# A change to a kernel

A Trainium2 kernel in raw Bass. Each change is traced through the code before it is run; then its result is given, and at the end why.

## The inputs

From the reference program:

~~~python
kernel_name = 'mk_pixart_seq_d4_seqx_r8_3ad432'
~~~

The reference program's inputs, by name, type and shape:

~~~text
x: float32 [128, 64, 128]
cond_1024: float32 [128, 128]
ctx_1024: float32 [128, 64, 128]
mask_BxS2_bf0: bool [128, 64]
L0_xcond_ln_gamma: float32 [128]
L0_xcond_ln_beta: float32 [128]
L0_xcond_Wq: float32 [128, 128]
L0_xcond_Wk: float32 [128, 128]
L0_xcond_Wv: float32 [128, 128]
L0_xcond_router_W: float32 [384, 3]
L0_xcond_router_b: float32 [3]
L0_xcond_e_w1: float32 [3, 384, 256]
L0_xcond_e_b1: float32 [3, 256]
L0_xcond_e_w2: float32 [3, 256, 128]
L0_xcond_e_b2: float32 [3, 128]
L0_xcond_gate_w1: float32 [384, 128]
L0_xcond_gate_b1: float32 [128]
L0_xcond_gate_w2: float32 [128, 128]
L0_xcond_gate_b2: float32 [128]
L0_xcond_out_w: float32 [128, 128]
L0_xcond_out_b: float32 [128]
L1_xcond_ada_w: float32 [128, 768]
L1_xcond_ada_b: float32 [768]
L1_xcond_qkv_w: float32 [128, 384]
L1_xcond_qkv_b: float32 [384]
L1_xcond_sa_proj_w: float32 [128, 128]
L1_xcond_sa_proj_b: float32 [128]
L1_xcond_q_w: float32 [128, 128]
L1_xcond_q_b: float32 [128]
L1_xcond_kv_w: float32 [128, 256]
L1_xcond_kv_b: float32 [256]
L1_xcond_ca_proj_w: float32 [128, 128]
L1_xcond_ca_proj_b: float32 [128]
L1_xcond_fc1_w: float32 [128, 512]
L1_xcond_fc1_b: float32 [512]
L1_xcond_fc2_w: float32 [512, 128]
L1_xcond_fc2_b: float32 [128]
L2_xcond_W_mod: float32 [128, 768]
L2_xcond_b_mod: float32 [768]
L2_xcond_W_qkv: float32 [128, 384]
L2_xcond_b_qkv: float32 [384]
L2_xcond_W_proj: float32 [128, 128]
L2_xcond_b_proj: float32 [128]
L2_xcond_W_qc: float32 [128, 128]
L2_xcond_b_qc: float32 [128]
L2_xcond_W_kvc: float32 [128, 256]
L2_xcond_b_kvc: float32 [256]
L2_xcond_W_cproj: float32 [128, 128]
L2_xcond_b_cproj: float32 [128]
L2_xcond_W_mlp1: float32 [128, 512]
L2_xcond_b_mlp1: float32 [512]
L2_xcond_W_mlp2: float32 [512, 128]
L2_xcond_b_mlp2: float32 [128]
L3_xcond_ln1_w: float32 [256, 128]
L3_xcond_ln1_b: float32 [256]
L3_xcond_ln2_w: float32 [256, 128]
L3_xcond_ln2_b: float32 [256]
L3_xcond_ln3_w: float32 [256, 128]
L3_xcond_ln3_b: float32 [256]
L3_xcond_qkv_w: float32 [384, 128]
L3_xcond_sa_out_w: float32 [128, 128]
L3_xcond_q_w: float32 [128, 128]
L3_xcond_k_w: float32 [128, 128]
L3_xcond_v_w: float32 [128, 128]
L3_xcond_ca_out_w: float32 [128, 128]
L3_xcond_ffn_w1: float32 [512, 128]
L3_xcond_ffn_b1: float32 [512]
L3_xcond_ffn_w2: float32 [128, 512]
L3_xcond_ffn_b2: float32 [128]
~~~

## The kernel

This version passes the check below. Parts that the changes do not touch are left out, as marked.

~~~python
from contextlib import ExitStack
import concourse.bass as bass
import numpy as np
from concourse import mybir
F32 = mybir.dt.float32
U8 = mybir.dt.uint8
ALU = mybir.AluOpType
ACT = mybir.ActivationFunctionType
AX_X = mybir.AxisListType.X
D = 128
S = 64
B = 128
GB = 4
T = GB * S
NG = B // GB
NS = 4
ROUNDS = 8
GI = NS * ROUNDS
# ... lines 19 to 25 stand in the diff
EXP_TABLE, SILU_TABLE, GELU_TABLE, TANH_TABLE = range(4)
TT = T // 128
NH = 16
HD = D // NH
RG = 4
JH = NH // RG
HP = NH // 2
PV = 2 * HD
FC = 4
NE = 3
# ... lines 36 to 43 stand in the diff
for _name, _n in [("L0_xcond_ln_gamma", 1), ("L0_xcond_ln_beta", 1), ("L0_xcond_e_b1", 6), ("L0_xcond_e_b2", 3),
                  ("L0_xcond_gate_b1", 1), ("L0_xcond_gate_b2", 1), ("L0_xcond_out_b", 1),
                  ("L1_xcond_ada_b", 6), ("L1_xcond_qkv_b", 3), ("L1_xcond_sa_proj_b", 1), ("L1_xcond_q_b", 1),
                  ("L1_xcond_kv_b", 2), ("L1_xcond_ca_proj_b", 1), ("L1_xcond_fc1_b", 4), ("L1_xcond_fc2_b", 1),
# ... lines 48 to 53 left out
K_ID, K_COS, K_SIN, K_EPS, K_ONE = 0, 128, 192, 256, 258
# ... lines 55 to 76 left out
        self.found, self.count, self.sem = {}, {}, {}
    def start(self, sems):
        self.sem = sems
        self.count = {e: 0 for e in sems}
    def tick(self, engine, *names):
        self.count[engine] += 1
        for n in names:
            assert n not in self.found, n
            self.found[n] = (engine, self.count[engine])
        return self.sem[engine], 1
    def done(self, *name):
        engine, value = self.known.get(name, ("pe", 1))
        return self.sem[engine], value
class Piece:
    def __init__(self, name, engine, cost, emit, after, takes, gives, table, lag):
        self.name, self.engine, self.cost, self.emit = name, engine, cost, emit
        self.after, self.takes, self.gives, self.table, self.lag = after, takes, gives, table, lag
# ... lines 94 to 96 left out
        self.where, self.before, self.begin = {}, {}, {}
        ends, starts = {}, {}
        free = {e: 0.0 for e in self.order}
        bank_free, holder = [0.0] * BANKS, [None] * BANKS
        table = EXP_TABLE
        ready, waiting, next_of, left = [], {}, {}, {}
# ... lines 103 to 160 left out
        for _, n in takes:
# ... lines 162 to 168 left out
def build(nc, io, known):
    st = Steps(known)
    tick, done = st.tick, st.done
    with ExitStack() as ctx:
        def sb(name, shape, dt=F32):
            return ctx.enter_context(nc.sbuf_tensor(name, shape, dt))
        def sem(name):
            return ctx.enter_context(nc.semaphore(name))
        pair = [ctx.enter_context(nc.psum_tensor(f"pair{i}", [128, 1024], F32)) for i in range(BANKS // 2)]
        bank = [pair[i // 2][:, i % 2 * 512:i % 2 * 512 + 512] for i in range(BANKS)]
# ... lines 179 to 184 left out
        w0e1 = sb("w0e1", [128, NE, 3, 2 * D])
        w0e2 = sb("w0e2", [128, NE, 2, D])
        w0g1, w0g2, w0o = sb("w0g1", [128, 3, D]), sb("w0g2", [128, D]), sb("w0o", [128, D])
        w1 = {n: sb("w1" + n, [128, k, D]) for n, k in (("qkv", 3), ("proj", 1), ("q", 1), ("kv", 2), ("cproj", 1), ("fc1", 4), ("fc2", 4))}
        w2 = {n: sb("w2" + n, [128, k, D]) for n, k in (("qkv", 3), ("proj", 1), ("q", 1), ("kv", 2), ("cproj", 1), ("fc1", 4), ("fc2", 4))}
        w3 = {n: sb("w3" + n, [128, k, D]) for n, k in (("qkv", 3), ("proj", 1), ("q", 1), ("kv", 2), ("cproj", 1), ("fc1", 4), ("fc2", 4), ("rot", 4))}
        table = sb("table", [128, NM, B])
# ... lines 192 to 194 left out
        class Group:
            def __init__(self, n):
                self.n, self.stream = n, n % NS
                def own(name, shape, dt=F32):
                    key = f"{name}{self.stream}"
                    if key not in buffers:
                        buffers[key] = sb(key, shape, dt)
                    return buffers[key]
                self.x = own(f"x{n // NS % 2}_", [128, TT, D])
                self.ctx, self.cT = own("ctx", [128, TT, D]), own("cT", [128, T])
                self.stats, self.mv, self.rstd = own("stats", [128, 2, TT, 6]), own("mv", [128, 2, TT, 2]), own("rstd", [128, 2, TT])
                self.pd = own("pd", [128, TT, 128])
                self.pr = own("pr", [TT * NE, 128])
# ... lines 208 to 218 stand in the diff
                self.pT = halves[:, 1, :].rearrange("k (p h q) -> k p h q", p=2, q=128)
                self.hid = self.wide[:, 0:6, :]
                self.tmp = self.wide[:, 8:12, :]
# ... lines 222 to 227 stand in the diff
        spare = G1.wide[:].rearrange("p c t -> p (c t)").rearrange("p (c n) -> p c n", n=D)
        for i, w in enumerate((w1, w2, w3)):
            w["mod"] = spare[:, 6 * i:6 * i + 6, :]
        ident = konst[:, K_ID:K_ID + 128]
# ... lines 232 to 239 stand in the diff
        dve_done = sem("dve_steps_done")
        stored = [sem(f"group_stored_{n}") for n in range(NS)]
        x_loaded = [sem(f"next_x_loaded_{n}") for n in range(NS)]
# ... lines 243 to 258 stand in the diff
        out_rows = io["out"].rearrange("b s d -> (b s) d")
        def token_rows(rows, n):
            return rows[n * T:(n + 1) * T, :].rearrange("(t p) d -> p t d", p=128)
        def vector_in(name):
# ... lines 263 to 267 left out
        def chunks_in(t, name, rows=1):
            v = io[name]
            dst = t[:, :, :] if len(t.shape) == 3 else t[:, :]
# ... lines 271 to 300 left out
        at = 0
        for name, w, a, n in turned:
            v = io[name]
            src = v.rearrange("p (c n) -> p c n", n=D) if w == "fc2" else v.rearrange("(c p) n -> p c n", p=128)
            straight.append((stage[:, at:at + n, :], src))
            at += n
        seq_mask = io["mask_BxS2_bf0"].rearrange("(p b) k -> b p k", b=2)
        for b2 in range(2):
            straight.append((mask8[64 * b2:64 * b2 + 64], seq_mask[b2:b2 + 1].broadcast_to((64, B // 2, S))))
        vectors = [vector_in(n) for n in COLS]
# ... lines 311 to 322 stand in the diff
            (w1, "L1_xcond_", "kv_b", "ca_proj_b"), (w2, "L2_xcond_", "b_kvc", "b_cproj"))]
        fold = groups[2].wide[:].rearrange("p c t -> p (c t)").rearrange("p (c n) -> p c n", n=D)
        turn_in = [w0q[:], w0k[:], w0v[:]] + [w0e2[:, e, c, :] for e in range(NE) for c in range(2)]
# ... lines 326 to 333 left out
        with nc.Block() as block:
            @block.sync
            def _(sp):
# ... lines 337 to 343 left out
                sp.wait_ge(first_in, 32 * NS)
                sp.wait_ge(*done("route seq"))
                with nc.allow_non_contiguous_dma("router rows by sequence parity"):
                    sp.dma_start(route_dram.rearrange("b p e -> p b e"), route_seq[:]).then_inc(route_out, 16)
                sp.wait_ge(route_out, 16)
# ... lines 349 to 354 stand in the diff
                    pe.wait_ge(*done("folded", n - 3))
                b = bank[4 + n % 3][:, 0:dst.shape[-1]]
                ins = pe.transpose(b, w, ident) if rhs is None else pe.matmul(b, w, rhs, start=True, stop=True)
                ins.then_inc(*tick("pe", ("fold product", n)))
            @block.tensor
            def _(pe):
                pe.wait_ge(loaded, 16 * (n_sp + n_act))
                pe.wait_ge(*done("router pad"))
                pe.transpose(bank[7][:, 0:B], visits[NS].x[:, 0, :], ident).then_inc(*tick("pe", ("cond",)))
                for n, (w, i) in enumerate(blocks):
                    if n >= 4:
                        pe.wait_ge(*done("turned", n - 4))
                    pe.transpose(bank[n % 4][:, 0:D], stage[:, n, :], ident).then_inc(*tick("pe", ("turn", n)))
                    if n < len(folds):
                        pe_fold(pe, n)
                pe.wait_ge(*done("silu cond"))
                pe.matmul(bank[7][:, 16:20], condT, w0r[:, 2, :], start=True, stop=True)
                for n, (w, v, _) in enumerate(passed):
# ... lines 373 to 382 stand in the diff
                    ins = pe.matmul(bank[7][:, (n + 1) * D:(n + 2) * D], col(name).broadcast_to((128, 128)), ident, start=True, stop=True)
                ins.then_inc(*tick("pe", ("bias rows",)))
            @block.scalar
            def _(act):
                with nc.allow_non_contiguous_dma("per-feature vectors"):
                    for dst, src in vectors:
                        act.dma_start(dst, src).then_inc(loaded, 16)
                act.wait_ge(*done("condT"))
                act.activation(silT, condT, ACT.Silu).then_inc(*tick("act", ("silu cond",)))
# ... lines 392 to 397 left out
            def _(dve):
# ... lines 399 to 413 left out
                for n, (w, i) in enumerate(rot_of):
                    src = w3[w][:, i, :].rearrange("p (h t d) -> p h t d", h=RG, t=2)
                    dst = w3["rot"][:, n, :].rearrange("p (h t d) -> p h t d", h=RG, t=2)
                    dve.tensor_scalar(dst[:, :, 0, :], src[:, :, 1, :], -1.0, None, ALU.mult)
                    dve.tensor_copy(dst[:, :, 1, :], src[:, :, 0, :])
                dve.wait_ge(*done("passed"))
                for n, (_, _, b) in enumerate(passed):
                    ins = dve.tensor_tensor(b, b, bank[7][:, 2 * n:2 * n + 1], ALU.add)
# ... lines 422 to 432 stand in the diff
        st.start(sems)
        def claim(pe, name):
            for other in plan.before[name]:
                pe.wait_ge(*done("free", other))
            return tile(name)
        def tile(name):
            return bank[plan.where[name]]
# ... lines 440 to 444 left out
        def pe_turn_in(pe, G):
# ... lines 446 to 448 left out
            for t in range(TT):
                ins = pe.transpose(b[:, t * 128:(t + 1) * 128], G.ctx[:, t, :], ident)
            ins.then_inc(*tick("pe", ("mm", (G.n, "in"))))
        def pe_product(pe, name, pairs):
            b = claim(pe, name)
            for i, (w, m) in enumerate(pairs):
                ins = pe.matmul(b[0:w.shape[-1], 0:T], w, m, start=(i == 0), stop=(i == len(pairs) - 1))
            ins.then_inc(*tick("pe", ("mm", name)))
        def pe_token_product(pe, name, pairs):
            b = claim(pe, name)
# ... lines 459 to 469 stand in the diff
            for n, pairs in enumerate(products):
                for i, (w, m) in enumerate(pairs):
                    ins = pe.matmul(b[:, n * T:(n + 1) * T], w, m, start=(i == 0), stop=(i == len(pairs) - 1))
            ins.then_inc(*tick("pe", ("mm", name)))
        def pe_values(pe, G, tag, src, w):
            b = claim(pe, (G.n, tag, "v"))
            for p in range(TT):
                ins = pe.matmul(b[:, p * D:(p + 1) * D], src[:, p * 128:(p + 1) * 128], w, start=True, stop=True)
            ins.then_inc(*tick("pe", ("mm", (G.n, tag, "v"))))
# ... lines 479 to 493 left out
        def pe_turn_probs(pe, G, tag, c):
# ... lines 495 to 497 left out
            for p in range(2):
                for rr in range(2):
                    for jj in range(2):
                        a = p * 256 + jj * 128
                        t = (4 * p + 2 * rr + jj) * 128
                        ins = pe.transpose(b[:, t:t + 128], G.ss[:, 2 * c + rr, a:a + 128], ident)
            ins.then_inc(*tick("pe", ("mm", (G.n, tag, "pT", c))))
        def pe_mix(pe, G, tag):
# ... lines 506 to 516 left out
            for odd in range(2):
                one = konst[:, K_ONE + odd * PV:K_ONE + odd * PV + 2 * PV]
                for m in range(HP // 2):
# ... lines 520 to 536 stand in the diff
        def act_out(act, G, name, dst, bias, *names, func=ACT.Identity):
            act.wait_ge(*done("mm", (G.n, *name)))
            act.activation(dst, tile((G.n, *name))[0:dst.shape[0], 0:T], func, bias=bias)\
                .then_inc(*tick("act", ("free", (G.n, *name)), *names))
# ... lines 541 to 543 left out
        def dve_stats(dve, G, tag):
            x, stats, mv, _, _ = norm_of(G, tag)
            for t in range(TT):
                dve.bn_stats(stats[:, t, :], x[:, t, :]).then_inc(*tick("dve", ("stats", G.n, tag, t)))
            for t in range(TT):
                dve.wait_ge(*done("stats", G.n, tag, t))
                dve.bn_aggr(mv[:, t, :], stats[:, t, :]).then_inc(*tick("dve", *([("var", G.n, tag)] if t else [])))
        def act_rstd(act, G, tag, eps):
            _, _, mv, rstd, _ = norm_of(G, tag)
            act.wait_ge(*done("var", G.n, tag))
# ... lines 554 to 565 stand in the diff
            out = norm_of(G, tag)[4]
# ... lines 567 to 580 stand in the diff
            if tag == "0":
                act.activation(dst[:], tile(name)[:, 0:T], ACT.Identity, scale=col("L0_xcond_ln_gamma"), bias=col("L0_xcond_ln_beta"))\
                    .then_inc(*tick("act", ("free", name), ("xn", G.n, tag)))
            else:
                act.activation(dst[:], tile(name)[:, 0:T], ACT.Copy).then_inc(*tick("act", ("free", name), ("xn", G.n, tag)))
        def act_values(act, G, tag):
            name = (G.n, tag, "v")
            act.wait_ge(*done("mm", name))
            src = tile(name)[:, 0:T].rearrange("k (h o e d) -> k h o e d", h=TT * HP // 2, o=2, e=2)
            for b2 in range(2):
                dst = G.vb[:, b2].rearrange("k p m (t w) -> k (p m) t w", t=3)
                for e in range(2):
                    end = [("free", name), ("vb", G.n, tag)] if (b2, e) == (1, 1) else []
                    act.activation(dst[64 * e:64 * e + 64, :, 0:3:2, HD * e:HD * e + HD], src[64 * b2:64 * b2 + 64, :, :, e, :],
                                   ACT.Copy).then_inc(*tick("act", *end))
        def act_exp(act, G, tag, c):
            name = (G.n, tag, "pT", c)
            act.wait_ge(*done("mm", name))
            act.activation(G.pT[:, :, 4 * c:4 * c + 4, :].rearrange("k p h q -> k p (h q)"),
# ... lines 600 to 606 stand in the diff
            act.activation(rec, rec, ACT.Exp, scale=-1.0).then_inc(*tick("act", ("rec", G.n, tag)))
        def dve_rotary(dve, G, tag, n, dst, name):
            wide = lambda a: konst[:, a:a + S].unsqueeze(1).broadcast_to((128, GB, S))
            both = (G.n, tag, n)
            dve.wait_ge(*done("mm", both))
            dve.tensor_tensor(seqs(dst[:]), seqs(tile(both)[:, 0:T]), wide(K_COS), ALU.mult).then_inc(*tick("dve", ("cos", G.n, tag, n)))
            dve.tensor_tensor(seqs(G.rot[:]), seqs(tile(both)[:, T:2 * T]), wide(K_SIN), ALU.mult)\
                .then_inc(*tick("dve", ("free", both), ("sin", G.n, tag, n)))
# ... lines 615 to 617 left out
        def sp_keys(sp, G, tag):
            n = copies(G, tag)
            if n > 1:
                before, last = (G.n - NS, "3x") if tag == "1s" else (G.n, attentions[attentions.index(tag) - 1])
# ... lines 622 to 628 left out
        def dve_scores(dve, G, tag, c, masked):
# ... lines 630 to 635 left out
            if masked:
                for r in range(2):
                    dve.tensor_tensor(quads(ss)[:, r], quads(s)[:, r], G.pen[:].unsqueeze(2).broadcast_to((128, 2, JH, S)), ALU.add)\
                        .then_inc(*tick("dve", ("masked", G.n, tag, c, r), *([("free", name)] if r else [])))
# ... lines 640 to 642 left out
            dve.wait_ge(*done("max", G.n, tag, c))
            dve.tensor_tensor(heads(ss), heads(s), top.unsqueeze(2).broadcast_to((128, 4 * JH, S)), ALU.subtract)\
                .then_inc(*tick("dve", ("sub", G.n, tag, c), *([] if masked else [("free", name)])))
# ... lines 646 to 661 stand in the diff
                dve.wait_ge(*done("biased", G.n, end))
            dve.wait_ge(*done("mm", name))
            dve.tensor_tensor(G.x[:], tile(name)[:, 0:T].rearrange("p (t d) -> p t d", t=TT), G.x[:], ALU.add)\
                .then_inc(*tick("dve", ("free", name), ("x", G.n, end)))
        def pe_scores0(pe, G):
            pe.wait_ge(*done("xn", G.n, "0"))
            pe.wait_ge(*done("kT", G.n, "0"))
            b = claim(pe, (G.n, "0", "s"))
            for q in range(GB):
                ins = pe.matmul(b[64 * (q % 2):64 * (q % 2) + 64, (q // 2) * S:(q // 2 + 1) * S],
                                G.xn[:, q * S:(q + 1) * S], G.kT[:, q * S:(q + 1) * S], start=True, stop=True)
            ins.then_inc(*tick("pe", ("mm", (G.n, "0", "s"))))
        def softmax0(G):
            pairs = lambda ap: ap.rearrange("q (p k) -> q p k", k=S)
            wide = lambda ap: ap.unsqueeze(2).broadcast_to((128, GB // 2, S))
# ... lines 677 to 817 left out
        def put(G, name, engine, cost, emit, *after, takes=(), gives=(), table=None, lag=0.0):
            full = lambda t: (G.n, *t)
            pieces.append(Piece((G.n, name), engine, cost, emit, [a if len(a) == 2 and isinstance(a, tuple) else (G.n, a) for a in after],
                                [(full(t), n) for t, n in takes], [full(t) for t in gives], table, lag))
        def put_product(G, name, tile_name, cost, mats, *after, wait=()):
            def emit(pe):
                for w in wait:
# ... lines 825 to 849 stand in the diff
                pe_two_products(pe, (G.n, tag, name), [[(straight, src[:])], [(turned, src[:])]])
            put(G, name + tag, "pe", 2 * PE_MM, emit, *before, takes=[((tag, name), 1)])
        def queries(G, tag, L, cross, before, ready, bq):
            w = weights[L]
            wq = w["q"][:, 0, :] if cross else w["qkv"][:, 0, :]
            if L < 3:
                put_product(G, "q" + tag, (tag, "q"), PE_MM, [(wq, G.xn[:])], before, wait=[ready])
# ... lines 857 to 877 left out
        def values(G, tag, L, cross, before, src, ready):
            w = weights[L]
            def emit(pe):
                pe.wait_ge(*done(*ready))
                pe_values(pe, G, tag, src, w["kv"][:, 1, :] if cross else w["qkv"][:, 2, :])
            put(G, "v" + tag, "pe", PE_MM + 0.06, emit, *before, takes=[((tag, "v"), 1)])
            put(G, "vb" + tag, "act", ACT_VALUES, lambda act: act_values(act, G, tag), "v" + tag, gives=[(tag, "v")])
        def attention(G, tag, masked, *also):
            put(G, "s" + tag, "pe", PE_SCORES, lambda pe: pe_scores(pe, G, tag), "qT" + tag, "km" + tag,
                takes=[((tag, "s", 0), 2), ((tag, "s", 1), 2)])
            for c in range(2):
                put(G, f"sub{c}" + tag, "dve", (3.7 if masked else 2 * DVE_1024), lambda dve, c=c: dve_scores(dve, G, tag, c, masked),
                    "s" + tag, *also, gives=[(tag, "s", c)])
                put(G, f"turn{c}" + tag, "pe", 8 * 0.109, lambda pe, c=c: pe_turn_probs(pe, G, tag, c), f"sub{c}" + tag, takes=[((tag, "pT", c), 2)])
                put(G, f"exp{c}" + tag, "act", ACT_1024, lambda act, c=c: act_exp(act, G, tag, c), f"turn{c}" + tag, gives=[(tag, "pT", c)], table=EXP_TABLE)
# ... lines 893 to 913 stand in the diff
                def pe_h(pe, h=h, chunks=chunks):
                    pe.wait_ge(*done("xn", G.n, tag))
                    pe_two_products(pe, (G.n, tag, "h", h), [[(w["fc1"][:, c, :], G.xn[:])] for c in chunks])
                def act_h(act, h=h, chunks=chunks):
                    name = (G.n, tag, "h", h)
                    act.wait_ge(*done("mm", name))
                    for k, c in enumerate(chunks):
                        act.activation(G.hid[:, c, :], tile(name)[:, k * T:(k + 1) * T], func, bias=col(b1, c))\
# ... lines 922 to 937 stand in the diff
                act_out(act, G, ("0", "k"), G.kT[:], 0.0, ("kT", n, "0"))
            put(G, "kT0", "act", ACT_256, act_k0, "k0", gives=[("0", "k")])
            put(G, "s0", "pe", 0.45, lambda pe: pe_scores0(pe, G), "xn0", "kT0", takes=[(("0", "s"), 1)])
# ... lines 941 to 963 left out
            for e in range(NE):
                put(G, f"e{e}", "pe", 2 * PE_MM, lambda pe, e=e: pe_expert0(pe, G, e), f"silu{e + 1}", takes=[(("0", "e", e), 1)])
                put(G, f"r{e}", "dve", DVE_PTR + (0.53 if e else 0), lambda dve, e=e: dve_expert0(dve, G, e), f"e{e}", "spread0",
                    *([f"r{e - 1}"] if e else []), gives=[("0", "e", e)])
            def dve_gate_all(dve):
# ... lines 969 to 975 stand in the diff
                if n >= NS:
                    dve.wait_ge(*done("x", n - NS, "3"))
                dve.tensor_scalar(G.pen[:], mask8[:, n * (GB // 2):(n + 1) * (GB // 2), :], -3e38, 1e10, ALU.mult, ALU.mult)\
                    .then_inc(*tick("dve", ("pen", n)))
                dve.wait_ge(*done("pen", n))
            def sp_load_x(sp):
                if n >= 2 * NS:
                    sp.wait_ge(stored[G.stream], 16 * (n // NS - 1))
# ... lines 984 to 996 left out
            put(G, "pen", "dve", 0.3, dve_in, *([(n - NS, "x3")] if n >= NS else []))
            put_block0(G)
            for L, p in ((1, "L1_xcond_"), (2, "L2_xcond_"), (3, "L3_xcond_")):
# ... lines 1000 to 1032 stand in the diff
        plan = Timetable(pieces)
        with nc.Block() as block:
            @block.sync
            def _(sp):
                for piece in plan.order["sp"]:
                    piece.emit(sp)
                for n in range(NS):
                    sp.wait_ge(stored[n], 16 * ROUNDS)
            @block.tensor
            def _(pe):
# ... lines 1043 to 1045 left out
            def _(act):
                act_tables(act, 6)
                table = EXP_TABLE
# ... lines 1049 to 1090 left out
    for _ in range(2):
# ... lines 1092 to 1098 left out
~~~

## The check

Each version is built for the chip and then run in the instruction-level simulator with its race detector on. The run must end, and the outputs must be finite and agree with the reference within bounds. A version can fail by a data race, a semaphore race, a deadlock, NaN or inf, wrong values, a read of memory that it has not written, or a refusal by the build. The simulator fills memory that was never written with NaN and refuses most reads of bytes that still belong to an earlier tile.

## Change 1, to the kernel above

~~~diff
--- before.py
+++ after.py
@@ -19,7 +19,7 @@
 assert GI == NG
 PE_MM, PE_TURN, PE_SCORES, PE_MIX = 0.44, 0.12, 1.05, 1.95
 ACT_256, ACT_BIAS, ACT_SBUF, ACT_1024, ACT_VALUES, ACT_MODULATE, ACT_TABLE = 0.34, 0.43, 0.42, 0.95, 1.08, 1.18, 1.37
-POOL_ADD = 0.8
+POOL_ADD, POOL_APPLY = 0.74, 0.8
 DVE_256, DVE_PTR, DVE_1024, DVE_SMALL, DVE_TWO, DVE_STATS, DVE_APPLY = 0.36, 0.42, 1.195, 0.16, 0.95, 0.61, 0.51
 HOP, TO_PE_HOP, PE_HOP, LEAD = 0.07, 0.2, 0.24, 12.0
 ORDER = {}
@@ -36,8 +36,9 @@
 BANKS = 8
 SCALE = float(HD) ** -0.5
 SCALE0 = float(D) ** -0.5
-M1, M2, M3, MA, MGATE = 0, 6, 12, 18, 24
-NM = 25
+MA, MGATE = 0, 6
+NM = 7
+SETS = ["1a", "1g", "1m", "1h", "2a", "2g", "2m", "2h", "3a", "3b", "3m"]
 COLS = {}
 def _column(name, n):
     COLS[name] = (sum(k for _, k in COLS.values()), n)
@@ -208,11 +209,10 @@
                 self.pen = own("pen", [128, GB // 2, S])
                 self.xn = own("xn", [128, T])
                 self.qT, self.kT, self.km = own("qT", [128, T]), own("kT", [128, T]), own("km", [128, JH, T])
-                self.rot, self.oT = own("rot", [128, T]), own("oT", [128, T])
+                self.rot, self.mod = own("rot", [128, T]), own("mod", [128, 2, TT, 2, D])
                 self.vb = own("vb", [128, 2, GB // 2, HP // 2, 3 * PV])
                 self.small = own("small", [128, 6, TT * 4])
                 self.mx = own("mx", [128, 3, RG, 2 * JH])
-                self.rec = own("rec", [128, T])
                 self.wide = own("wide", [128, 16, T])
                 halves = self.wide[:].rearrange("p c t -> p (c t)").rearrange("p (a n) -> p a n", a=2)
                 self.ss = halves[:, 0, :].rearrange("q (r n) -> q r n", r=RG)
@@ -222,6 +222,7 @@
                 self.sq = self.wide[:, 12, :]
                 self.prob = [self.wide[:, i, :] for i in (6, 7, 13)]
                 self.cn = self.rot
+                self.rec, self.oT = self.wide[:, 13, :], self.wide[:, 14, :]
         visits = [Group(n) for n in range(GI)]
         groups = visits[0:NS]
         G0, G1 = groups[0:2]
@@ -232,8 +233,6 @@
         def col(name, i=0):
             a, _ = COLS[name]
             return cols[:, a + i:a + i + 1]
-        def per_seq(G, i):
-            return table[:, i, G.n * GB:(G.n + 1) * GB].unsqueeze(2).broadcast_to((128, GB, S))
         def seqs(ap):
             return ap.rearrange("p (b s) -> p b s", b=GB)
         pe_done, act_done = sem("pe_steps_done"), sem("act_steps_done")
@@ -243,16 +242,19 @@
         ctx_loaded = [sem(f"next_ctx_loaded_{n}") for n in range(NS)]
         probs_out = [sem(f"probs_written_{n}") for n in range(NS)]
         probs_in = [sem(f"probs_spread_{n}") for n in range(NS)]
+        mods_in = [sem(f"modulation_loaded_{n}") for n in range(NS)]
         keys_in = [sem(f"masked_keys_copied_{n}") for n in range(NS)]
         pool_done = sem("pool_steps_done")
         sems = {"pe": pe_done, "act": act_done, "dve": dve_done, "pool": pool_done}
         loaded = sem("weights_loaded")
         first_in = sem("first_group_loaded")
         route_out, route_in = sem("route_table_written"), sem("route_table_spread")
-        nums = [s.num for s in (*sems.values(), *stored, *x_loaded, *ctx_loaded, *probs_out, *probs_in, *keys_in)]
+        mods_out = sem("modulation_rows_written")
+        nums = [s.num for s in (*sems.values(), *stored, *x_loaded, *ctx_loaded, *probs_out, *probs_in, *mods_in, *keys_in)]
         assert sorted(nums) == list(range(min(nums), max(nums) + 1))
         counters = range(min(nums), max(nums) + 1)
         route_dram = nc.dram_tensor("route_by_parity", (2, B // 2, 4), F32).ap()
+        mods_dram = nc.dram_tensor("modulation_by_sequence", (B, len(SETS), 2 * D), F32).ap()
         probs_dram = [nc.dram_tensor(f"probs_by_expert_{n}", (NE, TT, 128), F32).ap() for n in range(NS)]
         x_rows = io["x"].rearrange("b s d -> (b s) d")
         c_rows = io["ctx_1024"].rearrange("b s d -> (b s) d")
@@ -311,12 +313,22 @@
         n_sp, n_act = len(straight), len(vectors)
         rot_of = [("qkv", 0), ("qkv", 1), ("q", 0), ("kv", 0)]
         condT, silT = G0.qT[:, 0:B], G0.kT[:, 0:B]
-        tables = ([(M1 + i, w1["mod"][:, i, :], silT, col("L1_xcond_ada_b", i), i in (1, 4)) for i in range(6)]
-                  + [(M2 + i, w2["mod"][:, i, :], silT, col("L2_xcond_b_mod", i), i in (1, 4)) for i in range(6)]
-                  + [(M3 + i, w3["mod"][:, i, :], condT, col(f"L3_xcond_ln{i // 2 + 1}_b", i % 2), i % 2 == 0) for i in range(6)]
-                  + [(MA + 2 * e + h, w0e1[:, e, 2, h * D:(h + 1) * D], condT, col("L0_xcond_e_b1", 2 * e + h), False)
-                     for e in range(NE) for h in range(2)]
-                  + [(MGATE, w0g1[:, 2, :], condT, col("L0_xcond_gate_b1"), False)])
+        tables = ([(MA + 2 * e + h, w0e1[:, e, 2, h * D:(h + 1) * D], condT, col("L0_xcond_e_b1", 2 * e + h))
+                   for e in range(NE) for h in range(2)]
+                  + [(MGATE, w0g1[:, 2, :], condT, col("L0_xcond_gate_b1"))])
+        mods = groups[3].wide[:].rearrange("p c t -> p (c t)")[:, 0:len(SETS) * 2 * D].rearrange("p (k n) -> p k n", n=D)
+        mod_rows, gate_bias = [], []
+        for L, w, given, scales, name in ((1, w1, silT, (1, 4), "L1_xcond_ada_b"), (2, w2, silT, (1, 4), "L2_xcond_b_mod"), (3, w3, condT, (0, 2, 4), None)):
+            places = {1: ("1a", 0), 0: ("1a", 1), 2: ("1g", 0), 4: ("1m", 0), 3: ("1m", 1), 5: ("1h", 0)} if L < 3 else \
+                {0: ("3a", 0), 1: ("3a", 1), 2: ("3b", 0), 3: ("3b", 1), 4: ("3m", 0), 5: ("3m", 1)}
+            for i in range(6):
+                tag, which = places[i]
+                at = 2 * SETS.index(f"{L}{tag[1]}") + which
+                bias = col(name, i) if name else col(f"L3_xcond_ln{i // 2 + 1}_b", i % 2)
+                mod_rows.append((w["mod"][:, i, :], given, bias, 1.0 if i in scales else 0.0, at))
+        for tag, name in (("1g", "L1_xcond_sa_proj_b"), ("1h", "L1_xcond_fc2_b"), ("2g", "L2_xcond_b_proj"), ("2h", "L2_xcond_b_mlp2")):
+            gate_bias.append((col(name), 2 * SETS.index(tag)))
+        n_tables, n_rows = len(tables), len(tables) + len(mod_rows)
         passed = [(w["proj"], col(p + qkv, 2), col(p + b)) for w, p, qkv, b in (
             (w1, "L1_xcond_", "qkv_b", "sa_proj_b"), (w2, "L2_xcond_", "b_qkv", "b_proj"))]
         passed += [(w["cproj"], col(p + kv, 1), col(p + b)) for w, p, kv, b in (
@@ -349,6 +361,9 @@
                 for b2 in range(2):
                     sp.dma_start(route_tok[64 * b2:64 * b2 + 64], route_dram[b2:b2 + 1].broadcast_to((64, B // 2, 4))).then_inc(route_in, 16)
                 sp.wait_ge(route_in, 32)
+                sp.wait_ge(*done("modulation rows"))
+                sp.dma_start(mods_dram.rearrange("b k n -> b (k n)"), mods[:].rearrange("p k n -> p (k n)")).then_inc(mods_out, 16)
+                sp.wait_ge(mods_out, 16)
             def pe_fold(pe, n):
                 w, rhs, dst, _ = folds[n]
                 if n >= 3:
@@ -373,10 +388,18 @@
                     ins = pe.matmul(bank[7][:, 2 * n:2 * n + 1], w[:, 0, :], v, start=True, stop=True)
                 ins.then_inc(*tick("pe", ("passed",)))
                 pe.wait_ge(*done("turned", len(blocks) - 1))
-                for n, (m, w, rhs, _, _) in enumerate(tables):
+                for n, (m, w, rhs, _) in enumerate(tables):
                     if n >= 4:
                         pe.wait_ge(*done("table", n - 4))
-                    pe.matmul(bank[n % 4][0:w.shape[-1], 0:B], w, rhs, start=True, stop=True).then_inc(*tick("pe", ("table product", n)))
+                    pe.matmul(bank[n % 4][:, 0:B], w, rhs, start=True, stop=True).then_inc(*tick("pe", ("table product", n)))
+                pe.wait_ge(*done("biases passed"))
+                for n, (w, given, bias, _, _) in enumerate(mod_rows, n_tables):
+                    pe.wait_ge(*done("table", n - 4))
+                    pe.matmul(bank[n % 4][:, 0:D], given, w, start=True, stop=False)
+                    pe.matmul(bank[n % 4][:, 0:D], bias.broadcast_to((128, 128)), ident, start=False, stop=True).then_inc(*tick("pe", ("table product", n)))
+                for n, (bias, _) in enumerate(gate_bias, n_rows):
+                    pe.wait_ge(*done("table", n - 4))
+                    pe.matmul(bank[n % 4][:, 0:D], bias.broadcast_to((128, 128)), ident, start=True, stop=True).then_inc(*tick("pe", ("table product", n)))
                 pe.wait_ge(*done("biases passed"))
                 pe.wait_ge(*done("route seq"))
                 for n, name in enumerate(("L1_xcond_ca_proj_b", "L2_xcond_b_cproj", "L3_xcond_ffn_b2")):
@@ -422,11 +445,17 @@
                 ins.then_inc(*tick("dve", ("biases passed",)))
                 dve.tensor_copy(route_seq[:, NE:4], bank[7][:, 16 + NE:20])
                 dve.tensor_tensor(route_seq[:, 0:NE], bank[7][:, 16:16 + NE], rbias[:], ALU.add).then_inc(*tick("dve", ("route seq",)))
-                for n, (m, w, rhs, b, one) in enumerate(tables):
+                for n, (m, _, _, b) in enumerate(tables):
                     dve.wait_ge(*done("table product", n))
-                    rows = slice(0, w.shape[-1])
-                    dve.tensor_scalar(table[rows, m, :], bank[n % 4][rows, 0:B], b, 1.0 if one else 0.0, ALU.add, ALU.add)\
-                        .then_inc(*tick("dve", ("table", n)))
+                    dve.tensor_scalar(table[:, m, :], bank[n % 4][:, 0:B], b, None, ALU.add).then_inc(*tick("dve", ("table", n)))
+                for n, (_, _, _, one, at) in enumerate(mod_rows, n_tables):
+                    dve.wait_ge(*done("table product", n))
+                    dve.tensor_scalar(mods[:, at, :], bank[n % 4][:, 0:D], one, None, ALU.add).then_inc(*tick("dve", ("table", n)))
+                dve.wait_ge(*done("table", n_rows - 1))
+                for n, (_, at) in enumerate(gate_bias, n_rows):
+                    dve.wait_ge(*done("table product", n))
+                    end = [("modulation rows",)] if n == n_rows + len(gate_bias) - 1 else []
+                    dve.tensor_tensor(mods[:, at + 1, :], bank[n % 4][:, 0:D], mods[:, at, :], ALU.mult).then_inc(*tick("dve", ("table", n), *end))
                 dve.wait_ge(*done("bias rows"))
                 dve.tensor_copy(bias_tok[:], bank[7][:, D:4 * D].rearrange("p (n d) -> p n d", n=3))
         nc.all_engine_barrier(sems_to_clear=counters)
@@ -459,11 +488,6 @@
             for t in range(TT):
                 for i, (m, w) in enumerate(pairs):
                     ins = pe.matmul(b[:, t * 128:(t + 1) * 128], m[:, t * 128:(t + 1) * 128], w, start=(i == 0), stop=(i == len(pairs) - 1))
-            ins.then_inc(*tick("pe", ("mm", name)))
-        def pe_turn_back(pe, name, src):
-            b = claim(pe, name)
-            for t in range(TT):
-                ins = pe.transpose(b[:, t * 128:(t + 1) * 128], src[:, t * 128:(t + 1) * 128], ident)
             ins.then_inc(*tick("pe", ("mm", name)))
         def pe_two_products(pe, name, products):
             b = claim(pe, name)
@@ -520,17 +544,12 @@
                     ins = pe.matmul(b[32 * m:32 * m + 32, T:2 * T].rearrange("f (p q) -> f p q", p=2), one,
                                     G.pT[:, :, 2 * m + odd, :], start=not odd, stop=bool(odd))
             ins.then_inc(*tick("pe", ("mm", (G.n, tag, "o"))))
-        def pe_mlp_out(pe, G, tag, w, tokens):
+        def pe_mlp_out(pe, G, tag, w):
             b = claim(pe, (G.n, tag, "y"))
-            if tokens:
-                for t in range(TT):
-                    for c in range(FC):
-                        pe.wait_ge(*done("h", G.n, tag, c))
-                        ins = pe.matmul(b[:, t * 128:(t + 1) * 128], G.hid[:, c, t * 128:(t + 1) * 128], w[:, c, :], start=(c == 0), stop=(c == FC - 1))
-            else:
+            for t in range(TT):
                 for c in range(FC):
                     pe.wait_ge(*done("h", G.n, tag, c))
-                    ins = pe.matmul(b[:, 0:T], w[:, c, :], G.hid[:, c, :], start=(c == 0), stop=(c == FC - 1))
+                    ins = pe.matmul(b[:, t * 128:(t + 1) * 128], G.hid[:, c, t * 128:(t + 1) * 128], w[:, c, :], start=(c == 0), stop=(c == FC - 1))
             ins.then_inc(*tick("pe", ("mm", (G.n, tag, "y"))))
         def act_tables(act, number):
             act.add_instruction(mybir.InstLoadActFuncSet(name=nc.get_next_instruction_name(), act_func_set_id=number, ins=[], outs=[]))
@@ -554,12 +573,37 @@
             act.activation(rstd, mv[:, :, 1], ACT.Ln, bias=konst[:, K_EPS + eps:K_EPS + eps + 1]).then_inc(*tick("act", ("ln", G.n, tag)))
             act.wait_ge(*done("ln", G.n, tag))
             act.activation(rstd, rstd, ACT.Exp, scale=-0.5).then_inc(*tick("act", ("rstd", G.n, tag)))
-        def dve_apply(dve, G, tag):
+        def loads(G, tag):
+            return G.n // NS * len(SETS) + SETS.index(tag) + 1
+        def mod_slot(G, tag):
+            return G.mod[:, loads(G, tag) % 2]
+        def sp_mods(sp, G, tag):
+            n, k = loads(G, tag), SETS.index(tag)
+            if n > 2:
+                before, last = (G.n, SETS[k - 2]) if k >= 2 else (G.n - NS, SETS[k - 2])
+                if last[1] in "gh":
+                    end = last[0] + "s" if last[1] == "g" else last[0]
+                    sp.wait_ge(*done("gated", before, end))
+                    sp.wait_ge(*done("biased", before, end))
+                else:
+                    sp.wait_ge(*done("normed", before, last))
+            rows = mods_dram[G.n * GB:(G.n + 1) * GB, k, :].rearrange("(t b) n -> b t n", b=2)
+            for b2 in range(2):
+                sp.dma_start(mod_slot(G, tag)[64 * b2:64 * b2 + 64].rearrange("p t w d -> p t (w d)"),
+                             rows[b2:b2 + 1].broadcast_to((64, TT, 2 * D))).then_inc(mods_in[G.stream], 16)
+        def pool_apply(pool, G, tag):
             x, _, mv, rstd, out = norm_of(G, tag)
-            dve.wait_ge(*done("rstd", G.n, tag))
+            pool.wait_ge(*done("rstd", G.n, tag))
+            modulated = tag in SETS
             for t in range(TT):
-                dve.tensor_scalar(out[:, t, :], x[:, t, :], mv[:, t, 0:1], rstd[:, t:t + 1], ALU.subtract, ALU.mult)\
-                    .then_inc(*tick("dve", *([("normed", G.n, tag)] if t else [])))
+                pool.tensor_scalar(out[:, t, :], x[:, t, :], mv[:, t, 0:1], rstd[:, t:t + 1], ALU.subtract, ALU.mult)\
+                    .then_inc(*tick("pool", *([("whitened" if modulated else "normed", G.n, tag)] if t else [])))
+            if modulated:
+                pool.wait_ge(mods_in[G.stream], 32 * loads(G, tag))
+                pool.wait_ge(*done("whitened", G.n, tag))
+                pool.tensor_tensor(out, out, mod_slot(G, tag)[:, :, 0, :], ALU.mult).then_inc(*tick("pool", ("scaled", G.n, tag)))
+                pool.wait_ge(*done("scaled", G.n, tag))
+                pool.tensor_tensor(out, out, mod_slot(G, tag)[:, :, 1, :], ALU.add).then_inc(*tick("pool", ("normed", G.n, tag)))
         def pe_turn_norm(pe, G, tag):
             pe.wait_ge(*done("normed", G.n, tag))
             b = claim(pe, (G.n, tag, "n"))
@@ -567,14 +611,6 @@
             for t in range(TT):
                 ins = pe.transpose(b[:, t * 128:(t + 1) * 128], out[:, t, :], ident)
             ins.then_inc(*tick("pe", ("mm", (G.n, tag, "n"))))
-        def act_modulate(act, G, tag, scale, shift, dst):
-            name = (G.n, tag, "n")
-            act.wait_ge(*done("mm", name))
-            for q in range(GB):
-                seq = G.n * GB + q
-                act.activation(dst[:, q * S:(q + 1) * S], tile(name)[:, q * S:(q + 1) * S], ACT.Identity,
-                               scale=table[:, scale, seq:seq + 1], bias=table[:, shift, seq:seq + 1])\
-                    .then_inc(*tick("act", *([("free", name), ("xn", G.n, tag)] if q == GB - 1 else [])))
         def act_normed(act, G, tag, dst):
             name = (G.n, tag, "n")
             act.wait_ge(*done("mm", name))
@@ -600,7 +636,7 @@
                            two_banks(name)[:].rearrange("k (p n) -> k p n", p=2), ACT.Exp, scale=SCALE)\
                 .then_inc(*tick("act", ("free", name), ("pT", G.n, tag, c)))
         def act_mix(act, G, tag):
-            name, rec = (G.n, tag, "o"), G.rec[:]
+            name, rec = (G.n, tag, "o"), G.rec
             act.wait_ge(*done("mm", name))
             act.activation(rec, tile(name)[:, T:2 * T], ACT.Ln).then_inc(*tick("act", ("ln sum", G.n, tag)))
             act.wait_ge(*done("ln sum", G.n, tag))
@@ -646,16 +682,26 @@
         def dve_mix(dve, G, tag):
             name = (G.n, tag, "o")
             dve.wait_ge(*done("rec", G.n, tag))
-            dve.tensor_tensor(G.oT[:], tile(name)[:, 0:T], G.rec[:], ALU.mult)\
+            dve.tensor_tensor(G.oT, tile(name)[:, 0:T], G.rec, ALU.mult)\
                 .then_inc(*tick("dve", ("free", name), ("oT", G.n, tag)))
-        def dve_gated(dve, G, name, bias, gate, end):
-            name = (G.n, *name)
+        def dve_gated(dve, G, name, tag, end):
+            name, x, change = (G.n, *name), G.x, G.tmp[:, 3, :].rearrange("p (t d) -> p t d", t=TT)
             dve.wait_ge(*done("mm", name))
-            dve.scalar_tensor_tensor(seqs(G.tmp[:, 3, :]), seqs(tile(name)[:, 0:T]), bias, gate, ALU.add, ALU.mult)\
+            dve.wait_ge(mods_in[G.stream], 32 * loads(G, tag))
+            dve.tensor_tensor(change, tile(name)[:, 0:T].rearrange("p (t d) -> p t d", t=TT), mod_slot(G, tag)[:, :, 0, :], ALU.mult)\
                 .then_inc(*tick("dve", ("free", name), ("gated", G.n, end)))
+        def dve_add_gated(dve, G, end):
+            change = G.tmp[:, 3, :].rearrange("p (t d) -> p t d", t=TT)
+            dve.wait_ge(*done("biased", G.n, end))
+            dve.wait_ge(*done("gated", G.n, end))
+            dve.tensor_tensor(G.x[:], G.x[:], change, ALU.add).then_inc(*tick("dve", ("x", G.n, end)))
         def pool_bias(pool, G, which, ready, end):
             pool.wait_ge(*done(*ready))
             pool.tensor_tensor(G.x[:], G.x[:], bias_tok[:, which:which + 1, :].broadcast_to((128, TT, D)), ALU.add).then_inc(*tick("pool", ("biased", G.n, end)))
+        def pool_gated_bias(pool, G, ready, tag, end):
+            pool.wait_ge(mods_in[G.stream], 32 * loads(G, tag))
+            pool.wait_ge(*done(*ready))
+            pool.tensor_tensor(G.x[:], G.x[:], mod_slot(G, tag)[:, :, 1, :], ALU.add).then_inc(*tick("pool", ("biased", G.n, end)))
         def dve_residual(dve, G, name, biased, end):
             name = (G.n, *name)
             if biased:
@@ -825,25 +871,32 @@
                     pe.wait_ge(*done(*w))
                 pe_product(pe, (G.n, *tile_name), mats)
             put(G, name, "pe", cost, emit, *after, takes=[(tile_name, 1)])
-        def norm(G, tag, before, ready, scale, shift, dst, eps):
+        def norm(G, tag, before, ready, scale, dst, eps):
             def dve_first(dve):
                 if ready is not None:
                     dve.wait_ge(*ready)
                 dve_stats(dve, G, tag)
             put(G, "st" + tag, "dve", DVE_STATS, dve_first, *before)
             put(G, "rstd" + tag, "act", 0.48, lambda act: act_rstd(act, G, tag, eps), "st" + tag, table=EXP_TABLE)
-            put(G, "ap" + tag, "dve", DVE_APPLY, lambda dve: dve_apply(dve, G, tag), "rstd" + tag)
+            if scale:
+                load_mods(G, tag)
+            put(G, "ap" + tag, "pool", POOL_APPLY + (2 * POOL_ADD if scale else 0), lambda pool: pool_apply(pool, G, tag), "rstd" + tag,
+                *(["ld" + tag] if scale else []))
             put(G, "nT" + tag, "pe", 2 * PE_TURN, lambda pe: pe_turn_norm(pe, G, tag), "ap" + tag, takes=[((tag, "n"), 1)])
-            if scale is not None:
-                put(G, "xn" + tag, "act", ACT_MODULATE, lambda act: act_modulate(act, G, tag, scale, shift, dst), "nT" + tag, gives=[(tag, "n")])
-            else:
-                put(G, "xn" + tag, "act", ACT_BIAS if tag == "0" else ACT_256, lambda act: act_normed(act, G, tag, dst), "nT" + tag, gives=[(tag, "n")])
-        def add_gated(G, src, tag, before, ready):
-            def emit(pe):
-                pe.wait_ge(*done(*ready))
-                pe_turn_back(pe, (G.n, tag, "back"), src)
-            put(G, "bk" + tag, "pe", 2 * PE_TURN, emit, before, takes=[((tag, "back"), 1)])
-            put(G, "x" + tag, "dve", DVE_256, lambda dve: dve_residual(dve, G, (tag, "back"), False, tag), "bk" + tag, gives=[(tag, "back")])
+            put(G, "xn" + tag, "act", ACT_BIAS if tag == "0" else ACT_256, lambda act: act_normed(act, G, tag, dst), "nT" + tag, gives=[(tag, "n")])
+        def load_mods(G, tag):
+            k = SETS.index(tag)
+            n, last = (G.n, SETS[k - 2]) if k >= 2 else (G.n - NS, SETS[k - 2])
+            users = []
+            if n >= 0:
+                end = last[0] + "s" if last[1] == "g" else last[0]
+                users = [(n, "gt" + end), (n, "b" + end)] if last[1] in "gh" else [(n, "ap" + last)]
+            put(G, "ld" + tag, "sp", 0.15, lambda sp: sp_mods(sp, G, tag), *users, lag=2.3)
+        def add_gated(G, name, tag, end, norm_tag, after):
+            load_mods(G, tag)
+            put(G, "b" + end, "pool", POOL_ADD, lambda pool: pool_gated_bias(pool, G, ("normed", G.n, norm_tag), tag, end), "ap" + norm_tag, "ld" + tag)
+            put(G, "gt" + end, "dve", DVE_PTR, lambda dve: dve_gated(dve, G, name, tag, end), after, "ld" + tag, gives=[name])
+            put(G, "x" + end, "dve", 0.43, lambda dve: dve_add_gated(dve, G, end), "gt" + end, "b" + end)
         def put_turned(G, name, tag, L, straight, turned, before, src, ready):
             def emit(pe):
                 pe.wait_ge(*done(*ready))
@@ -893,21 +946,19 @@
             put(G, "mix" + tag, "pe", PE_MIX, lambda pe: pe_mix(pe, G, tag), "exp0" + tag, "exp1" + tag, "vb" + tag, takes=[((tag, "o"), 1)])
             put(G, "rec" + tag, "act", ACT_256 + ACT_SBUF, lambda act: act_mix(act, G, tag), "mix" + tag, table=EXP_TABLE)
             put(G, "oT" + tag, "dve", DVE_256, lambda dve: dve_mix(dve, G, tag), "rec" + tag, gives=[(tag, "o")])
-        def projection(G, tag, w, bias, gate, which=None, norm_tag=None):
-            if gate is not None:
-                put_product(G, "p" + tag, (tag, "proj"), PE_MM, [(w[:, 0, :], G.oT[:])], "oT" + tag, wait=[("oT", G.n, tag)])
-                put(G, "gt" + tag, "dve", DVE_PTR, lambda dve: dve_gated(dve, G, (tag, "proj"), bias, gate, tag), "p" + tag, gives=[(tag, "proj")])
-                add_gated(G, G.tmp[:, 3, :], tag, "gt" + tag, ("gated", G.n, tag))
-                return
+        def projection(G, tag, w, gate, which, norm_tag):
             def emit(pe):
                 pe.wait_ge(*done("oT", G.n, tag))
                 pe_token_product(pe, (G.n, tag, "proj"), [(G.oT, w[:, 0, :])])
             put(G, "p" + tag, "pe", PE_MM + 0.02, emit, "oT" + tag, takes=[((tag, "proj"), 1)])
+            if gate is not None:
+                add_gated(G, (tag, "proj"), gate, tag, norm_tag, "p" + tag)
+                return
             if which is not None:
                 put(G, "b" + tag, "pool", POOL_ADD, lambda pool: pool_bias(pool, G, which, ("normed", G.n, norm_tag), tag), "ap" + norm_tag)
             put(G, "x" + tag, "dve", DVE_256, lambda dve: dve_residual(dve, G, (tag, "proj"), which is not None, tag), "p" + tag,
                 *(["b" + tag] if which is not None else []), gives=[(tag, "proj")])
-        def mlp(G, tag, L, func, b1, b2, gate, end):
+        def mlp(G, tag, L, func, b1, gate, end):
             w = weights[L]
             for h in range(2):
                 chunks = (2 * h, 2 * h + 1)
@@ -922,16 +973,15 @@
                             .then_inc(*tick("act", ("h", G.n, tag, c), *([("free", name)] if k else [])))
                 put(G, f"f{h}" + tag, "pe", 2 * PE_MM, pe_h, "xn" + tag, takes=[((tag, "h", h), 1)])
                 put(G, f"h{h}" + tag, "act", 0.78, act_h, f"f{h}" + tag, gives=[(tag, "h", h)], table=TANH_TABLE if L == 2 else GELU_TABLE)
-            put(G, "y" + tag, "pe", 4 * PE_MM, lambda pe: pe_mlp_out(pe, G, tag, w["fc2"], gate is None), "h0" + tag, "h1" + tag, takes=[((tag, "y"), 1)])
+            put(G, "y" + tag, "pe", 4 * PE_MM, lambda pe: pe_mlp_out(pe, G, tag, w["fc2"]), "h0" + tag, "h1" + tag, takes=[((tag, "y"), 1)])
             if gate is None:
                 put(G, "b" + tag, "pool", POOL_ADD, lambda pool: pool_bias(pool, G, 2, ("normed", G.n, tag), end), "ap" + tag)
                 put(G, "x" + end, "dve", DVE_256, lambda dve: dve_residual(dve, G, (tag, "y"), True, end), "y" + tag, "b" + tag, gives=[(tag, "y")])
             else:
-                put(G, "gt" + tag, "dve", DVE_PTR, lambda dve: dve_gated(dve, G, (tag, "y"), col(b2), gate, end), "y" + tag, gives=[(tag, "y")])
-                add_gated(G, G.tmp[:, 3, :], end, "gt" + tag, ("gated", G.n, end))
+                add_gated(G, (tag, "y"), gate, end, tag, "y" + tag)
         def put_block0(G):
             n = G.n
-            norm(G, "0", [(n - NS, "x3"), "loadx"] if n >= NS else [], (x_loaded[G.stream], 16 * (n // NS)) if n >= NS else None, None, None, G.xn, 0)
+            norm(G, "0", [(n - NS, "x3"), "loadx"] if n >= NS else [], (x_loaded[G.stream], 16 * (n // NS)) if n >= NS else None, False, G.xn, 0)
             put_product(G, "k0", ("0", "k"), PE_MM, [(w0k[:], G.cT[:])], "c in", *([(n - NS, "km3x")] if n >= NS else []), wait=[("c", n)])
             def act_k0(act):
                 copied_before(act, G, "1s")
@@ -969,7 +1019,14 @@
                 dve.wait_ge(*done("gate", n))
                 dve.tensor_tensor(G.wide[:, 15, :], G.kT[:], G.sq[:], ALU.mult).then_inc(*tick("dve", ("gated", n, "0")))
             put(G, "gt0", "dve", DVE_256, dve_gate_all, f"r{NE - 1}", "gate0")
-            add_gated(G, G.wide[:, 15, :], "0", "gt0", ("gated", n, "0"))
+            def pe_back(pe):
+                pe.wait_ge(*done("gated", n, "0"))
+                b = claim(pe, (n, "0", "back"))
+                for t in range(TT):
+                    ins = pe.transpose(b[:, t * 128:(t + 1) * 128], G.wide[:, 15, t * 128:(t + 1) * 128], ident)
+                ins.then_inc(*tick("pe", ("mm", (n, "0", "back"))))
+            put(G, "bk0", "pe", 2 * PE_TURN, pe_back, "gt0", takes=[(("0", "back"), 1)])
+            put(G, "x0", "dve", DVE_256, lambda dve: dve_residual(dve, G, ("0", "back"), False, "0"), "bk0", gives=[("0", "back")])
         def put_visit(G):
             n = G.n
             def dve_in(dve):
@@ -1000,33 +1057,30 @@
                 eps = 0 if L == 3 else 1
                 s, c, a, b, m = (f"{L}{k}" for k in "sxabm")
                 w, last = weights[L], f"{L - 1}"
-                base = {1: M1, 2: M2, 3: M3}[L]
-                na, nb, nm = {1: ((1, 0), None, (4, 3)), 2: ((1, 0), None, (4, 3)), 3: ((0, 1), (2, 3), (4, 5))}[L]
-                na, nb, nm = ((base + t[0], base + t[1]) if t else (None, None) for t in (na, nb, nm))
-                ga, gm = (per_seq(G, base + 2), per_seq(G, base + 5)) if L < 3 else (None, None)
+                ga, gm = (f"{L}g", f"{L}h") if L < 3 else (None, None)
                 bias = {1: lambda k, i=0: col(p + {"q": "qkv_b", "proj": "sa_proj_b", "cq": "q_b", "ck": "kv_b",
                                                    "cproj": "ca_proj_b"}[k], i),
                         2: lambda k, i=0: col(p + {"q": "b_qkv", "proj": "b_proj", "cq": "b_qc", "ck": "b_kvc",
                                                    "cproj": "b_cproj"}[k], i)}.get(L)
                 ctx_src, ctx_ready, ctx_piece = (G.cn, ("xn", n, "2c"), "xn2c") if L == 2 else (G.cT, ("c", n), "c in")
                 xn_a = ("xn", n, a)
-                norm(G, a, ["x" + last], done("x", n, last), *na, G.xn, eps)
+                norm(G, a, ["x" + last], done("x", n, last), True, G.xn, eps)
                 queries(G, s, L, 0, "xn" + a, xn_a, bias("q", 0) if bias else 0.0)
                 keys(G, s, L, 0, ["xn" + a], G.xn, xn_a, bias("q", 1) if bias else 0.0)
                 values(G, s, L, 0, ["xn" + a], G.xn, xn_a)
                 attention(G, s, False, *(["xn2c"] if L == 2 else []))
                 keys(G, c, L, 1, ["s" + s, ctx_piece], ctx_src, ctx_ready, bias("ck") if bias else 0.0)
                 values(G, c, L, 1, ["mix" + s, ctx_piece], ctx_src, ctx_ready)
-                projection(G, s, w["proj"], bias("proj") if bias else None, ga)
-                norm(G, b, ["x" + s], done("x", n, s), *nb, G.xn, eps)
+                projection(G, s, w["proj"], ga, None, a)
+                norm(G, b, ["x" + s], done("x", n, s), L == 3, G.xn, eps)
                 queries(G, c, L, 1, "xn" + b, ("xn", n, b), bias("cq") if bias else 0.0)
                 attention(G, c, L == 1, *(["pen"] if L == 1 else []))
-                projection(G, c, w["cproj"], None, None, L - 1 if bias else None, b)
-                norm(G, m, ["x" + c], done("x", n, c), *nm, G.xn, eps)
-                b1, b2 = {1: ("fc1_b", "fc2_b"), 2: ("b_mlp1", "b_mlp2"), 3: ("ffn_b1", "ffn_b2")}[L]
-                mlp(G, m, L, ACT.Gelu_apprx_tanh if L == 2 else ACT.Gelu, p + b1, p + b2, gm, f"{L}")
+                projection(G, c, w["cproj"], None, L - 1 if bias else None, b)
+                norm(G, m, ["x" + c], done("x", n, c), True, G.xn, eps)
+                b1 = {1: "fc1_b", 2: "b_mlp1", 3: "ffn_b1"}[L]
+                mlp(G, m, L, ACT.Gelu_apprx_tanh if L == 2 else ACT.Gelu, p + b1, gm, f"{L}")
                 if L == 1:
-                    norm(G, "2c", ["mix" + c], done("mm", (n, c, "o")), None, None, G.cn, 1)
+                    norm(G, "2c", ["mix" + c], done("mm", (n, c, "o")), False, G.cn, 1)
             put(G, "store", "sp", 0.1, sp_store, "x3", lag=2.0)
         for G in visits:
             put_visit(G)
~~~

### Trace

**Step 1. The diff, hunk by hunk.**
- Constants: `POOL_APPLY` is added; `NM` goes from 25 to 7; `SETS` has 11 names.
- Group: `oT` and `rec` buffers are dropped, `mod` `[128, 2, TT, 2, D]` is added; `rec` becomes `wide[:, 13]`, `oT` becomes `wide[:, 14]`.
- `per_seq` goes. Semaphores `mods_in[0..3]` and `mods_out`, and DRAM `mods_dram`, are added.
- Setup: 7 tables, 18 `mod_rows`, 4 `gate_bias`; `mods` lies on `groups[3].wide`.
- SP writes `mods_dram`; PE and DVE get two new product loops over banks 0..3.
- `pe_turn_back` and `act_modulate` go; the MLP output is always by token.
- `dve_apply` becomes `pool_apply`; `loads`, `mod_slot` and `sp_mods` are new.
- `dve_gated` uses token layout; `dve_add_gated` and `pool_gated_bias` are new.
- `norm`, `load_mods`, `add_gated`, `projection`, `mlp`, block 0's turn-back and the layer loop are rewired.

**Step 2. Space.** Per stream, `oT` and `rec` give back 2 × 1024 B and `mod` takes 2·2·2·128·4 = 4096 B. Four streams grow by 8192 B. `table` shrinks by 18·128·4 = 9216 B. The total falls by 1024 B.

**Step 3. Do the setup rows fill `mods`, with the right values?** `mods` has 2816 columns, 22 rows of 128, within 4096. L1 writes places 1a/0, 1a/1, 1g/0, 1m/0, 1m/1, 1h/0: rows 0, 1, 2, 4, 5, 6. `gate_bias` writes `at + 1`: rows 3 and 7. L2 covers 8 to 15, and L3 16 to 21. All 22 are written. Scale first, shift second matches the removed `(1, 0)`, `(4, 3)` and L3's `(0, 1)`, `(2, 3)`, `(4, 5)`. The ones go to 1 and 4, or to 0, 2, 4, as before.

The product `matmul(given, w)` gives sequence rows by feature columns. The second product, broadcast bias as the stationary operand with `ident`, adds bias[n] to each row. Its `start=False` follows a `start=True` in the same bank, so it accumulates by the Trainium skill's PSUM page. Gate bias rows are bias × gate, and (p + b)·g = p·g + b·g.

**Step 4. Do the setup banks and waits order?** `n` runs 0..6, 7..24, 25..28. At n = 7, bank 3 was last read by table 3, and `pe.wait_ge(*done("table", n - 4))` names it. At n = 16 it is table 12, at n = 28 table 24. PE waits "biases passed", which DVE ticks before its table loop, so no cycle forms. DVE waits `done("table", n_rows - 1)` before reading `mods[:, at, :]`. SP waits "modulation rows", the last of those DVE ticks, then waits `mods_out` for 16 before the block ends. Whether `stage` overlaps `mods` is on left-out lines; PE waits for the last "turned" first in any case.

**Step 5. Is the semaphore range contiguous?** `mods_in` is created between `probs_in` and `keys_in` and is in `nums`; `mods_out` comes later and is outside. The assertion holds.

**Step 6. `rec` and `oT` inside `pT`.** Does anything still read `wide[13]` or `wide[14]`? `act_mix` waits `done("mm", name)` of the mix, the last reader of `pT`. The next writer is the next attention's `act_exp`: chunk 0 covers rows 8, 9, 12, 13 and chunk 1 covers 10, 11, 14, 15. For 1x that exp stands behind qT, xn1b, normed 1b, stats on x1s, and the proj product that read `oT`. The chain closes it. `prob[2]` in row 13 belongs to block 0, behind x3 of the earlier visit. `norm_of`'s `out` is left out, so its exact rows stay open.

**Step 7. Pool operands.** `pool.tensor_scalar(out, x, mv, rstd, subtract, mult)` and the two `tensor_tensor` calls touch SBUF only, so the GpSimd ban on PSUM is respected. The in-place steps wait "whitened" and "scaled", so each follows the Pool step whose output it reads and overwrites. `mv` and `rstd` are rewritten only after the next stats, which follow "normed" through xn and the next update of `x`.

**Step 8. Gated residual.** `pool_gated_bias` alters `G.x` after "normed", when stats and whitening have finished reading it. `dve_add_gated` waits "biased" and "gated". `change` is row 11, free after the mix, and outside `hid` rows 0..5. Bank release `("free", name)` is ticked by `dve_gated`, with `gives=[name]`. No fault there.

**Step 9. Modulation slots.** `loads` for visit 0 are 1a = 1, 1g = 2, 1m = 3, and 3m = 11; visit 4 starts at 12. The slot is `loads % 2`. Load 3 (1m, k = 2) waits "normed" of 1a, the slot's previous user. Load 4 (1h) waits "gated" and "biased" of 1s. Load 12 (k = 0) waits `SETS[-2]` = 3b of the earlier visit, which is load 10. The last, 88, waits load 86's user, 3a. Overwriting a slot is guarded.

The layout agrees too: `"(t b) n -> b t n"` puts sequence 2t + b2 on partitions 64·b2 onward.

**Step 10. What does a wait on `mods_in` prove?** Each load issues two DMAs, `.then_inc(mods_in[G.stream], 16)`, both slots on one semaphore. Load 1 has `n > 2` false, no wait. Load 2 also has none: `load_mods` gives both an empty `users` list for visit 0. So SP may issue four DMAs worth 64 increments on `mods_in[0]` with nothing between them. The consumer in `pool_apply` waits `32 * loads` = 32 for 1a.

Thirty-two can come from load 1's two DMAs, or from parts of load 1 and load 2 together. The Trainium skill's DMA page says completion is not FIFO per issuing engine and that two DMAs in flight on one semaphore can pass such a wait early; it asks for one semaphore per in-flight slot. Does SP wait on `mods_in` anywhere between loads? `sp_mods` waits only on `done(...)` steps, so no.

**Step 11. Does a later wait repair it?** Load 3 waits normed 1a, whose Pool chain waited for 32, but nothing waits for 64 first, so loads 2 and 3 can also be open together. In steady state load k + 1 waits only on the user of k − 1. The wait for load k therefore never has increments of its own alone. The same holds on all four streams. Timing (lag 2.3) makes early passing unlikely in practice, but no wait establishes it.

By contrast, the printed `route_in`, `loaded` and `first_in` waits ask for the whole total of what was issued.

**Step 12. Weighing.** Values, banks, space and step names hold. The weak place is `mods_in`: one counter for two slots in flight, already at the first two loads of visit 0, where `pool.wait_ge(mods_in[G.stream], 32 * loads(G, tag))` may be met by increments of 1g's DMAs. The forecast is a semaphore race, reported at that wait. A data race on `mod_slot` is the same fault seen second. What remains uncertain is whether the detector takes DMAs of one queue as ordered, and the unseen `norm_of` rows.

Verdict before the run: it fails with a semaphore race (chance of passing: 27 in 100).

### Result

The version failed with a semaphore race.

~~~text
SemaphoreRace: Pool (I-35394) waits for semaphore $123 modulation_loaded_0 >= 160, which can be met by SP (I-632) (incremented it to 144), SP (I-633) (incremented it to 160) and also by SP (I-633) (incremented it to 160), SP (I-649) (incremented it to 176): on hardware the wait may pass after either.
~~~

## Trying a fix

Steps 10 and 11 name it. The message's 160 is 32 × 5, load 2a, completed by I-632 and I-633; I-649, raising the same counter to 176, belongs to load 2g in the other slot. Each slot needs its own counter, at all three waits and the increment.

~~~diff
--- before.py
+++ after.py
@@ -243,5 +243,5 @@
         probs_out = [sem(f"probs_written_{n}") for n in range(NS)]
         probs_in = [sem(f"probs_spread_{n}") for n in range(NS)]
-        mods_in = [sem(f"modulation_loaded_{n}") for n in range(NS)]
+        mods_in = [sem(f"modulation_loaded_{n}") for n in range(2 * NS)]
         keys_in = [sem(f"masked_keys_copied_{n}") for n in range(NS)]
         pool_done = sem("pool_steps_done")
@@ -578,4 +578,7 @@
         def mod_slot(G, tag):
             return G.mod[:, loads(G, tag) % 2]
+        def mod_loaded(G, tag):
+            n = loads(G, tag)
+            return mods_in[2 * G.stream + n % 2], 32 * ((n + 1) // 2)
         def sp_mods(sp, G, tag):
             n, k = loads(G, tag), SETS.index(tag)
@@ -591,5 +594,5 @@
             for b2 in range(2):
                 sp.dma_start(mod_slot(G, tag)[64 * b2:64 * b2 + 64].rearrange("p t w d -> p t (w d)"),
-                             rows[b2:b2 + 1].broadcast_to((64, TT, 2 * D))).then_inc(mods_in[G.stream], 16)
+                             rows[b2:b2 + 1].broadcast_to((64, TT, 2 * D))).then_inc(mod_loaded(G, tag)[0], 16)
         def pool_apply(pool, G, tag):
             x, _, mv, rstd, out = norm_of(G, tag)
@@ -600,5 +603,5 @@
                     .then_inc(*tick("pool", *([("whitened" if modulated else "normed", G.n, tag)] if t else [])))
             if modulated:
-                pool.wait_ge(mods_in[G.stream], 32 * loads(G, tag))
+                pool.wait_ge(*mod_loaded(G, tag))
                 pool.wait_ge(*done("whitened", G.n, tag))
                 pool.tensor_tensor(out, out, mod_slot(G, tag)[:, :, 0, :], ALU.mult).then_inc(*tick("pool", ("scaled", G.n, tag)))
@@ -688,5 +691,5 @@
             name, x, change = (G.n, *name), G.x, G.tmp[:, 3, :].rearrange("p (t d) -> p t d", t=TT)
             dve.wait_ge(*done("mm", name))
-            dve.wait_ge(mods_in[G.stream], 32 * loads(G, tag))
+            dve.wait_ge(*mod_loaded(G, tag))
             dve.tensor_tensor(change, tile(name)[:, 0:T].rearrange("p (t d) -> p t d", t=TT), mod_slot(G, tag)[:, :, 0, :], ALU.mult)\
                 .then_inc(*tick("dve", ("free", name), ("gated", G.n, end)))
@@ -700,5 +703,5 @@
             pool.tensor_tensor(G.x[:], G.x[:], bias_tok[:, which:which + 1, :].broadcast_to((128, TT, D)), ALU.add).then_inc(*tick("pool", ("biased", G.n, end)))
         def pool_gated_bias(pool, G, ready, tag, end):
-            pool.wait_ge(mods_in[G.stream], 32 * loads(G, tag))
+            pool.wait_ge(*mod_loaded(G, tag))
             pool.wait_ge(*done(*ready))
             pool.tensor_tensor(G.x[:], G.x[:], mod_slot(G, tag)[:, :, 1, :], ALU.add).then_inc(*tick("pool", ("biased", G.n, end)))
~~~

Loads 1, 3, 5 wait for 32, 64, 96 on one counter, loads 2, 4, 6 on the other. Load k + 2 is issued only after the users of load k, which waited for its full count, so its increments follow every wait they could disturb. Four semaphores are added; they stay contiguous and inside `nums`, and no buffer grows. The main risk is a hidden race of a norm's output, on left-out lines, with `rec` or `oT` in `wide`. Chance of passing: 82 in 100.

The patched version passed the check.

The run confirms that the race is gone and that no fault hidden behind it shows; the patched version was not run on a chip. The patch cures the fault. It costs four semaphores and gives up no overlap, since the guards in `sp_mods` are unchanged and two loads may still be in flight, now on separate counters. The forecast's risk around `rec` and `oT` was a guess at left-out lines, and the run reports nothing there.

## Why change 1 failed

The rule is that a DMA increment which a wait did not count, and which could meet it in place of one that it counted, must be ordered after that wait, or after the increments that it counted. A chip could be harmed too: the Trainium skill's DMA page reports stale reads from this pattern in one test program on trn2. A wrong result on a chip is not run here. Before the change the modulation came from the resident `table`, so no load counter was needed.

The trace in hindsight. The forecast was right. Steps 10 and 11 decided it.

Step 11 is false in "The wait for load k therefore never has increments of its own alone": load 88 is the stream's last, and 32 × 88 = 2816 is the whole total.

Step 12's "already at the first two loads of visit 0" is not borne out: the message names a later wait. SP's timetable order is in left-out lines, so whether loads 1 and 2 overlap stays open. Steps 4 and 6 left `stage` and `norm_of` open; the patched version reports no fault there. The data race on `mod_slot`, named second, is the same fault, and the patched version does not have it.

To carry over. When a change double-buffers DMA loads on one running counter, check whether the next load can be issued both before the wait for the current one has passed and before all the increments of the current one have arrived. A guard against overwriting one slot does not by itself order a counter that both slots share. One semaphore per slot is ordered when that guard follows the slot's wait.
